# A change to a kernel

A Trainium2 kernel in raw Bass. Each change is traced through the code before it is run; then its result is given, and at the end why.

## The inputs

The reference program's inputs, by name, type and shape:

~~~text
L0_attn_x: float32 [2, 1024, 128]
L0_attn_ln1_w: float32 [128]
L0_attn_ln2_w: float32 [128]
L0_attn_time_decay: float32 [128]
L0_attn_time_first: float32 [128]
L0_attn_time_mix_k: float32 [128]
L0_attn_time_mix_v: float32 [128]
L0_attn_time_mix_r: float32 [128]
L0_attn_W_key: float32 [128, 128]
L0_attn_W_value: float32 [128, 128]
L0_attn_W_recept: float32 [128, 128]
L0_attn_W_out: float32 [128, 128]
L0_attn_time_mix_k2: float32 [128]
L0_attn_time_mix_r2: float32 [128]
L0_attn_W_key2: float32 [128, 512]
L0_attn_W_value2: float32 [512, 128]
L0_attn_W_recept2: float32 [128, 128]
L0_ffn_wg: float32 [128, 8]
L0_ffn_w1: float32 [8, 128, 512]
L0_ffn_b1: float32 [8, 512]
L0_ffn_w2: float32 [8, 512, 128]
L0_ffn_b2: float32 [8, 128]
L1_attn_qk_w: float32 [128, 128]
L1_attn_qk_b: float32 [128]
L1_attn_v_w: float32 [128, 128]
L1_attn_v_b: float32 [128]
L1_attn_hash_a: float32 [10]
L1_ffn_Wg: float32 [8, 128, 512]
L1_ffn_Wu: float32 [8, 128, 512]
L1_ffn_Wd: float32 [8, 512, 128]
~~~

## The kernel

This version passes the check below. Parts that the changes do not touch are left out, as marked.

~~~python
import math
from contextlib import ExitStack
import concourse.bass as bass
from concourse import mybir
ALU = mybir.AluOpType
ACT = mybir.ActivationFunctionType
AX = mybir.AxisListType
F32 = mybir.dt.float32
F16 = mybir.dt.float16
F32R = mybir.dt.float32r
P = 128
B, T, C = 2, 1024, 128
N = B * T
NT = N // P
CH = 512
NC = N // CH
TPC = CH // P
CPB = T // CH
E = 8
# ... lines 20 to 23 left out
HEADS = 16
DH = C // HEADS
HPG = 4
HG = HEADS // HPG
NG = B * HG
# ... lines 29 to 34 stand in the diff
RMS_EPS = 1e-6
LN_EPS = 1e-5
WKV_EPS = 1e-8
CLIP = 20.0
W_SCALE = 256.0
# ... lines 40 to 43 left out
def schedule(chunks, order):
    return [(s - p, p) for s in range(chunks + len(order) - 1) for p in order if 0 <= s - p < chunks]
def chain(eng, sem, count=None):
    count = [0] if count is None else count
    def link(ins):
        count[0] += 1
        ins.then_inc(sem, 1)
        eng.wait_ge(sem, count[0])
    return link
# ... lines 53 to 55 left out
def scale_raw(nc, pool, g, e):
# ... lines 57 to 59 left out
    if e >= 1:
        pool.wait_ge(g.w0h_ready, e)
        nc.gpsimd.tensor_tensor(g.w0l[:, e - 1, :], g.raw0[:, e - 1, :], g.w0h[:, e - 1, :], ALU.subtract)
# ... lines 63 to 65 left out
def time_mix(nc, g, a):
    with ExitStack() as ctx:
        def sb(name, shape, dt=F32):
            return ctx.enter_context(nc.sbuf_tensor(name, shape, dt))
        def sem(name):
            return ctx.enter_context(nc.semaphore(name))
        rows = sb("rows", [64, P])
# ... lines 73 to 82 left out
        ex = sb("ex", [P, 2, 3, CH])
# ... lines 84 to 90 left out
        pb = g.pb
# ... lines 92 to 96 left out
        w_in = sem("w_in")
# ... lines 98 to 117 left out
        dve_step = sem("tm_dve_step")
        block = ctx.enter_context(nc.Block())
        plan = schedule(NC, (2, 1, 0, 3, 4))
        @block.sync
        def _(sp):
            def load_x(c):
                sp.dma_start(g.x0[:, c * TPC:(c + 1) * TPC, :], a.x_tiles[:, c * TPC:(c + 1) * TPC, :]).then_inc(x_in[c], 16)
            load_x(0)
            for i, v in enumerate((a.ln1_w, a.ln2_w, a.decay, a.first, a.mix_k, a.mix_v, a.mix_r, a.mix_k2, a.mix_r2)):
                sp.dma_start(rows[i:i + 1, :], v.rearrange("(a n) -> a n", a=1)).then_inc(rows_in, 16)
            sp.dma_start(rows[B1:NCOLS, :], a.b1.rearrange("e (k p) -> (e k) p", p=P)).then_inc(rows_in, 16)
            load_x(1)
            for w, src in ((w_k, a.W_key), (w_v, a.W_value), (w_r, a.W_recept)):
                sp.dma_start(w[:, :], src).then_inc(w_in, 16)
            for c in range(2, NC):
                load_x(c)
            sp.dma_start(w_o[:, :], a.W_out).then_inc(wo_in, 16)
            for e in range(E):
                sp.dma_start(g.raw0[:, e, 0:H], a.w1[e]).then_inc(g.raw0_in[e // 2], 16)
                sp.dma_start(g.raw0[:, e, H:2 * H].rearrange("p (k c) -> p k c", k=HC),
                             a.w2[e].rearrange("(k p) c -> p k c", p=P)).then_inc(g.raw0_in[e // 2], 16)
        @block.gpsimd
        def _(pool):
# ... lines 141 to 144 left out
            nc.gpsimd.memset(g.minus_half[:, :], -0.5).then_inc(ident_ready, 1)
            pool.wait_ge(ident_ready, 3)
            for c, phase in plan:
                if phase == 0:
                    t = slice(c * TPC, (c + 1) * TPC)
                    pool.wait_ge(ms_ready, c + 1)
                    nc.gpsimd.tensor_tensor(rstd[:, t], ms[:, t], g.minus_half[:, 0:TPC], ALU.pow).then_inc(rstd_ready, 1)
# ... lines 152 to 154 left out
        def _(act):
            for c, phase in plan:
                if phase == 0:
                    act.wait_ge(x_in[c], 16)
                    for t in range(c * TPC, (c + 1) * TPC):
                        last = nc.scalar.activation(junk[:, :], g.x0[:, t, :], ACT.Square, accum_out=ss[:, t:t + 1])
# ... lines 161 to 165 left out
                if phase == 1:
                    for i in range(TPC):
# ... lines 168 to 172 left out
                        last = nc.scalar.activation(hx[:, c % 2, i, :], g.x0[:, t, :], ACT.Copy, scale=rstd[:, t:t + 1])
# ... lines 174 to 183 left out
                if phase == 3:
# ... lines 185 to 187 left out
                    nc.scalar.activation(ex[:, c % 2, 0, :], k_ps, ACT.Exp).then_inc(ex_ready, 1)
                    nc.scalar.activation(ex[:, c % 2, 1, :], k_ps, ACT.Exp,
                                         bias=g.cols[:, FIRST:FIRST + 1]).then_inc(ex_ready, 1)
                    nc.scalar.activation(ex[:, c % 2, 2, :], r_ps, ACT.Tanh, scale=0.5).then_inc(ex_ready, 1)
                    high_part(nc, act, g, c)
        @block.vector
        def _(dve):
            link = chain(dve, dve_step)
# ... lines 196 to 198 left out
            for c, phase in plan:
                h, sh = shifted(hT, c)
                if phase == 0:
                    t = slice(c * TPC, (c + 1) * TPC)
                    dve.wait_ge(ss_ready, c + 1)
                    nc.vector.tensor_scalar(ms[:, t], ss[:, t], 1.0 / C, RMS_EPS, ALU.mult, ALU.add).then_inc(ms_ready, 1)
# ... lines 205 to 220 left out
                if phase == 3:
# ... lines 222 to 244 left out
                    nc.vector.scalar_tensor_tensor(out=yT[:, c % 2, :], in0=th, scalar=1.0, in1=ektv[:, :],
                                                   op0=ALU.add, op1=ALU.mult).then_inc(y_ready, 1)
                    dve.wait_ge(y_ready, c + 1)
                if phase == 4:
                    dve.wait_ge(out_ready, c + 1)
                    nc.vector.scalar_tensor_tensor(
                        out=g.x1[:, c * TPC:(c + 1) * TPC, :].rearrange("p t c -> p (t c)"), in0=out_bank(c), scalar=0.5,
                        in1=g.x0[:, c * TPC:(c + 1) * TPC, :].rearrange("p t c -> p (t c)"),
                        op0=ALU.mult, op1=ALU.add).then_inc(x1_ready, 1)
        @block.tensor
        def _(pe):
            pe.wait_ge(ident_ready, 2)
            pe.wait_ge(rows_in, 16 * 10)
            nc.tensor.transpose(pb[:, 7, 0:NCOLS], rows[0:NCOLS, :], g.ident[0:NCOLS, 0:NCOLS]).then_inc(cols_turned, 1)
            for c, phase in plan:
# ... lines 260 to 266 left out
                if phase == 2:
                    if c == 0:
                        pe.wait_ge(w_in, 48)
# ... lines 270 to 286 left out
def channel_mix(nc, g, a, m, ctx):
    stage = Shared()
    def sb(name, shape, dt=F32):
        return ctx.enter_context(nc.sbuf_tensor(name, shape, dt))
    def sem(name):
        return ctx.enter_context(nc.semaphore(name))
# ... lines 293 to 306 left out
    stats = sb("stats2", [P, TPC, 6])
    mv = sb("mv2", [P, 2, TPC, 2])
    vare = sb("vare2", [P, 2, TPC])
    rs = sb("rs2", [P, 2, TPC])
    pb = g.pb
# ... lines 312 to 315 left out
    w_in = sem("cm_w_in")
# ... lines 317 to 328 left out
    stage.th_ready = th_ready = sem("cm_th_ready")
    val_ready = sem("cm_val_ready")
    val_used = sem("cm_val_used")
    vare_ready = sem("cm_vare_ready")
    rs_ready = sem("cm_rs_ready")
    junk_done = sem("cm_junk_done")
    stage.normed = normed = sem("cm_normed")
    dve_step = sem("cm_dve_step")
    plan = schedule(NC, (3, 2, 4, 5, 1, 0))
    def sync(sp):
        sp.dma_start(w_k[:, :], a.W_key2).then_inc(w_in, 16)
        sp.dma_start(w_v[:, :, :], a.W_value2.rearrange("(k p) c -> p k c", p=P)).then_inc(w_in, 16)
        sp.dma_start(w_r[:, :], a.W_recept2).then_inc(w_in, 16)
    def gpsimd(pool):
        for c, phase in plan:
            if phase == 0:
                t = slice(c * TPC, (c + 1) * TPC)
                pool.wait_ge(ms_ready, c + 1)
                nc.gpsimd.tensor_tensor(rstd[:, t], ms[:, t], g.minus_half[:, 0:TPC], ALU.pow).then_inc(rstd_ready, 1)
                scale_raw(nc, pool, g, NC + c)
            if phase == 4:
                pool.wait_ge(vare_ready, c + 1)
                nc.gpsimd.tensor_tensor(rs[:, c % 2, :], vare[:, c % 2, :], g.minus_half[:, 0:TPC], ALU.pow).then_inc(rs_ready, 1)
        scale_raw(nc, pool, g, E)
    def scalar(act):
        for c, phase in plan:
# ... lines 355 to 376 left out
    def vector(dve):
        link = chain(dve, dve_step)
        nc.vector.memset(hT[:, :, 0:1], 0.0).then_inc(zero_ready, 1)
        dve.wait_ge(zero_ready, 1)
        for c, phase in plan:
            h, sh = shifted(hT, c)
            rows = slice(c * TPC, (c + 1) * TPC)
            if phase == 0:
                dve.wait_ge(ss_ready, TPC * (c + 1))
                nc.vector.tensor_scalar(ms[:, rows], ss[:, rows], 1.0 / C, RMS_EPS, ALU.mult, ALU.add).then_inc(ms_ready, 1)
# ... lines 387 to 411 left out
            if phase == 4:
# ... lines 413 to 415 left out
                nc.vector.scalar_tensor_tensor(out=zc, in0=th[:, c % 2, :], scalar=1.0, in1=val_bank(c),
                                               op0=ALU.add, op1=ALU.mult).then_inc(val_used, 1)
# ... lines 418 to 427 left out
                if c >= 2:
                    dve.wait_ge(rs_ready, c - 1)
                nc.vector.tensor_scalar(vare[:, c % 2, :], mv[:, c % 2, :, 1], LN_EPS, None, ALU.add).then_inc(vare_ready, 1)
            if phase == 5:
                dve.wait_ge(rs_ready, c + 1)
# ... lines 433 to 437 left out
    def tensor(pe):
        for c, phase in plan:
# ... lines 440 to 446 left out
            if phase == 2:
                if c == 0:
                    pe.wait_ge(w_in, 48)
# ... lines 450 to 471 left out
    stage.sync = sync
    stage.gpsimd = gpsimd
    stage.scalar = scalar
    stage.vector = vector
    stage.tensor = tensor
    return stage
def route(nc, g, a, m, ctx, before, following):
    stage = Shared()
    def sb(name, shape, dt=F32):
        return ctx.enter_context(nc.sbuf_tensor(name, shape, dt))
    def sem(name):
        return ctx.enter_context(nc.semaphore(name))
# ... lines 484 to 503 left out
    pb = g.pb
# ... lines 505 to 508 left out
    w_in = sem("ro_w_in")
# ... lines 510 to 513 left out
    consts_ready = sem("ro_consts_ready")
# ... lines 515 to 524 left out
    dve_step = sem("ro_dve_step")
    def sync(sp):
        sp.dma_start(w_g[:, :], a.wg).then_inc(w_in, 16)
        sp.dma_start(b2[:, :], a.b2).then_inc(w_in, 16)
    def gpsimd(pool):
        nc.gpsimd.memset(upper[:, :], 1.0).then_inc(consts_ready, 1)
        nc.gpsimd.memset(ones[:, :], 1.0).then_inc(consts_ready, 1)
        nc.gpsimd.memset(resets[:, :, :], 1.0).then_inc(consts_ready, 1)
        nc.gpsimd.iota(rank[:, :, :], pattern=[[0, NT], [-1, E]], base=E, channel_multiplier=0,
                       allow_small_or_imprecise_dtypes=True).then_inc(consts_ready, 1)
        pool.wait_ge(consts_ready, 4)
        nc.gpsimd.affine_select(out=upper[:, :], in_=upper[:, :], compare_op=ALU.is_ge, fill=0.0,
                                base=0, pattern=[[1, P]], channel_multiplier=-1).then_inc(consts_ready, 1)
        nc.gpsimd.memset(resets[:, :, 0:1], 0.0).then_inc(consts_ready, 1)
    def scalar(act):
        for c in range(NC):
            cols = slice(c * CH, (c + 1) * CH)
# ... lines 542 to 547 left out
    def vector(dve):
        link = chain(dve, dve_step)
        following.begin_vector(dve)
        for c in range(NC):
            cols = slice(c * CH, (c + 1) * CH)
            dve.wait_ge(xh_ready, c + 1)
            nc.vector.tensor_tensor(g.xl[:, cols], xT[:, cols], g.xh[:, cols], ALU.subtract).then_inc(xl_ready, 1)
        dve.wait_ge(consts_ready, 6)
# ... lines 556 to 558 left out
        for k in range(TOPK):
# ... lines 560 to 567 left out
            if k == 0:
                link(nc.vector.scalar_tensor_tensor(out=rest[:, :, :], in0=oh, scalar=-3e38, in1=logit[:, :, :],
                                                    op0=ALU.mult, op1=ALU.add))
                src = rest
        nc.vector.tensor_tensor(gap[:, :], top[:, 1, :], top[:, 0, :], ALU.subtract).then_inc(gap_ready, 1)
# ... lines 573 to 575 left out
        link(nc.vector.tensor_tensor_scan(flat(upto), resets[:, :, :].rearrange("p e n -> p (e n)"), total_ps, 0.0,
                                          ALU.mult, ALU.add))
        link(nc.vector.tensor_tensor(flat(upto), flat(upto), total_ps, ALU.subtract))
        link(nc.vector.tensor_tensor(flat(upto), flat(upto), within_ps, ALU.add))
        link(nc.vector.scalar_tensor_tensor(out=flat(keep), in0=flat(upto), scalar=float(CAP), in1=flat(onehot),
                                            op0=ALU.is_le, op1=ALU.mult))
        dve.wait_ge(egap_ready, 1)
        link(nc.vector.tensor_scalar(esum[:, :], egap[:, :], 1.0, None, ALU.add))
# ... lines 584 to 589 left out
        nc.vector.tensor_tensor(g.gate[:, :, :], keep[:, :, 0, :], keep[:, :, 1, :], ALU.add).then_inc(gate_ready, 1)
        dve.wait_ge(gate_ready, 1)
        link(nc.vector.tensor_scalar(g.gate_down[:, :, :], g.gate[:, :, :], 1.0 / W_SCALE, None, ALU.mult))
    def tensor(pe):
        for c in range(NC):
            pe.wait_ge(before.normed, c + 1)
            if c == 1:
                pe.wait_ge(before.th_ready, NC)
            if c >= 2:
                pe.wait_ge(xh_ready, c - 1)
            for i in range(TPC):
                last = nc.tensor.transpose(tr_bank(c)[:, i * P:(i + 1) * P], g.x0[:, c * TPC + i, :], g.ident[:, :])
            last.then_inc(turned, 1)
        pe.wait_ge(w_in, 32)
# ... lines 604 to 609 left out
        pe.wait_ge(consts_ready, 6)
# ... lines 611 to 631 left out
    def take_bias(dve, c):
        rows = slice(c * TPC, (c + 1) * TPC)
        dve.wait_ge(bias_ready, c + 1)
        nc.vector.tensor_tensor(g.moe[:, rows, :].rearrange("p t c -> p (t c)"), bias_ps,
                                g.x0[:, rows, :].rearrange("p t c -> p (t c)"), ALU.add).then_inc(bias_used, 1)
        dve.wait_ge(bias_used, c + 1)
    def beside_tensor(pe, c, part):
        if part == 0 and c == 0:
            turn_gate(pe, 0)
        if part == 1:
# ... lines 642 to 644 left out
    def beside_scalar(act, c, part):
        if part == 0 and c == 0:
            take_gate(act, 0)
        if part == 1 and c < NC - 1:
            take_gate(act, c + 1)
    def beside_vector(dve, c, part):
        if part == 0:
            take_bias(dve, c)
    stage.beside_tensor = beside_tensor
    stage.beside_scalar = beside_scalar
    stage.beside_vector = beside_vector
    stage.sync = sync
    stage.gpsimd = gpsimd
    stage.scalar = scalar
    stage.vector = vector
    stage.tensor = tensor
    return stage
def experts(nc, g, a, m, ctx):
    stage = Shared()
    def sb(name, shape, dt=F32):
        return ctx.enter_context(nc.sbuf_tensor(name, shape, dt))
    def sem(name):
        return ctx.enter_context(nc.semaphore(name))
    RING = 4
    h32 = sb("h32", [P, RING, CH])
    hh = sb("hh", [P, 2, HC, CH], F16)
    b1_now = sb("b1_now", [P, HC])
    hl = sb("hl", [P, 2, HC, CH], F16)
# ... lines 673 to 684 stand in the diff
                step(0, e, c + 1)
            elif not final:
                step(0, e + 1, 0)
            if beside:
                beside(c, 0)
# ... lines 690 to 700 stand in the diff
            x = slice(c * CH, (c + 1) * CH)
            for k in range(HC):
                pe.wait_ge(hh_ready, q * HC + k + 1)
                w = slice(k * P, (k + 1) * P)
# ... lines 705 to 707 left out
        else:
            pe.wait_ge(hl_ready, q * HC + (RING + HC))
            pe.wait_ge(out_used, q + 1)
            for i in range(TPC):
                tok = slice(i * P, (i + 1) * P)
                for k in range(HC):
                    w2 = slice(H + k * P, H + (k + 1) * P)
# ... lines 715 to 721 left out
    def tensor(pe, before):
        every_expert(pe, lambda layer, e, c: step_tensor(pe, layer, e, c), lambda c, part: before.beside_tensor(pe, c, part))
# ... lines 724 to 739 left out
    def scalar(act, before):
        every_expert(act, lambda layer, e, c: step_scalar(act, layer, e, c), lambda c, part: before.beside_scalar(act, c, part))
    def vector(dve, before):
        def step(layer, e, c):
            q = e * NC + c
            if layer == 0:
# ... lines 746 to 748 left out
                for k in range(HC):
                    dve.wait_ge(hh_ready, q * HC + (k + 1 + RING))
                    nc.vector.tensor_tensor(hl[:, c % 2, k, :], h32[:, k, :], hh[:, c % 2, k, :], ALU.subtract).then_inc(hl_ready, 1)
            else:
                dve.wait_ge(out_ready, q + 3)
                for i in range(TPC):
                    t = c * TPC + i
                    last = nc.vector.scalar_tensor_tensor(
                        out=g.moe[:, t, :], in0=out_bank(c)[:, i * C:(i + 1) * C], scalar=g.gate_down_flat[:, bass.ds(e * NT + t, 1)],
# ... lines 758 to 768 stand in the diff
    stage.scalar = scalar
    stage.vector = vector
    stage.tensor = tensor
    return stage
def layer0_rest(nc, g, a):
    with ExitStack() as ctx:
# ... lines 775 to 779 left out
        ex = experts(nc, g, a, m, ctx)
        ro = route(nc, g, a, m, ctx, cm, ex)
        block = ctx.enter_context(nc.Block())
        @block.sync
# ... lines 784 to 793 stand in the diff
            ro.scalar(act)
            ex.scalar(act, ro)
        @block.vector
        def _(dve):
            cm.vector(dve)
            ro.vector(dve)
            ex.vector(dve, ro)
        @block.tensor
        def _(pe):
            cm.tensor(pe)
            ro.tensor(pe)
            ex.tensor(pe, ro)
def project(nc, g, a, m, ctx):
    stage = Shared()
    def sb(name, shape, dt=F32):
# ... lines 809 to 824 stand in the diff
    half = sb("pj_half", [P, NG * HPG])
    nsq = sb("pj_nsq", [P, NG, GT, HPG])
    qa = sb("pj_qa", [P, NG, GT, HPG])
    tmp = sb("pj_tmp", [P, NG, GT, HPG])
# ... lines 829 to 834 left out
    sc = sb("pj_sc", [P, 3, NG, HPG])
    longest = sb("pj_longest", [P, 1])
    n1 = sb("pj_n1", [P, NG, HPG])
    none = sb("pj_none", [P, 3, NG, HPG])
# ... lines 839 to 853 stand in the diff
    qkv_used = sem("pj_qkv_used")
    mx_ready = sem("pj_mx_ready")
    mxall_ready = sem("pj_mxall_ready")
    s2_ready = sem("pj_s2_ready")
    squares_ready = sem("pj_squares_ready")
    hashed_ready = sem("pj_hashed_ready")
    s_ready = sem("pj_s_ready")
# ... lines 861 to 887 stand in the diff
                                        ALU.mult).then_inc(hashed_ready, 1)
        heads = lambda buf: buf.rearrange("p g h -> p (g h)")
        clear_sides(nc, pool, m)
        pool.wait_ge(mx_ready, 1)
        nc.gpsimd.partition_all_reduce(heads(mxall[:, :, :]), heads(mx[:, :, :]), P,
                                       bass.bass_isa.ReduceOp.max).then_inc(mxall_ready, 1)
        pool.wait_ge(s2_ready, 1)
# ... lines 895 to 935 stand in the diff
                    for j, dst in enumerate((g.q, g.v)):
                        last = nc.vector.tensor_tensor(
                            dst[:, b * HG:(b + 1) * HG, t0 + i, :, :].rearrange("p g h d -> p g (h d)"),
                            qkv_ps(c)[:, i, j * C:(j + 1) * C].rearrange("p (g n) -> p g n", g=HG),
                            bcast[:, j * C:(j + 1) * C].rearrange("p (g n) -> p g n", g=HG), ALU.add)
# ... lines 941 to 945 left out
        link(nc.vector.tensor_reduce(every(nsq), rowsof(squares), AX.X, ALU.add))
        nc.vector.tensor_reduce(mx[:, :, :], nsq[:, :, :, :].rearrange("p g t h -> p g h t"), AX.X, ALU.max).then_inc(mx_ready, 1)
        dve.wait_ge(hashed_ready, NC)
        link(nc.vector.tensor_reduce(every(qa), rowsof(hashed), AX.X, ALU.add))
# ... lines 950 to 956 left out
        link(nc.vector.tensor_scalar(every(g.qbit), every(hq), 2.0, -1.0, ALU.mult, ALU.add))
# ... lines 958 to 960 left out
        for i, part in enumerate((nsq2, tmp)):
            link(nc.vector.tensor_scalar(every(part), every(part), -1.0, 0.5, ALU.mult, ALU.add))
            link(nc.vector.tensor_scalar(every(part), every(part), bcast[:, 2 * C + DH + i:2 * C + DH + i + 1], None, ALU.mult))
        link(nc.vector.tensor_tensor(every(tmp), every(tmp), every(nsq2), ALU.add))
        dve.wait_ge(s_ready, 1)
        link(nc.vector.tensor_tensor(pk[:, :, :, :], qa[:, :, :, :], per_head(sc[:, 0, :, :]), ALU.mult))
        link(nc.vector.tensor_tensor(every(pk), every(pk), every(tmp), ALU.add))
        nc.vector.tensor_scalar(every(hk), every(pk), 0.0, None, ALU.is_ge).then_inc(hk_ready, 1)
        dve.wait_ge(hk_ready, 1)
        link(nc.vector.tensor_scalar(every(g.kbit), every(hk), MASK, -MASK / 2, ALU.mult, ALU.add))
        dve.wait_ge(counts_ready, 1)
        link(nc.vector.tensor_reduce(n1[:, :, :], pb[:, 5, 0:NG * GT * HPG].rearrange("p (g t h) -> p g h t", g=NG, t=GT), AX.X, ALU.add))
        link(nc.vector.tensor_scalar(none[:, 0, :, :], n1[:, :, :], 0.0, MASK, ALU.is_equal, ALU.mult))
        link(nc.vector.tensor_scalar(none[:, 1, :, :], n1[:, :, :], float(T), MASK, ALU.is_equal, ALU.mult))
        link(nc.vector.tensor_tensor(none[:, 2, :, :], none[:, 0, :, :], none[:, 1, :, :], ALU.subtract))
# ... lines 976 to 996 stand in the diff
                    pe.wait_ge(qkv_used, c - 1)
                for i in range(TPC):
                    last = nc.tensor.matmul(qkv_ps(c)[:, i, :], xT[:, c % 2, i * P:(i + 1) * P], w_T[:, :], start=True, stop=True)
                last.then_inc(qkv_ready, 1)
# ... lines 1001 to 1007 stand in the diff
    stage.tensor = tensor
    return stage
def one_group(buf, G):
    if len(buf.shape) == 5:
        return buf[:, bass.ds(G, 1), :, :, :].rearrange("p o t h d -> p (o t h) d")
    return buf[:, bass.ds(G, 1), :, :].rearrange("p o t (h d) -> p (o t h) d", d=1)
def side_rows(buf, lo, n):
    return buf[:, :, :, lo:lo + n].rearrange("p t h d -> p (t h) d")
# ... lines 1016 to 1024 left out
def write_sides(nc, dve, g, G, qs, ks, scaled, step, ready, with_lift):
# ... lines 1026 to 1031 left out
    nc.vector.tensor_copy(side_rows(ks, 4, DH).bitcast(F32R), one_group(g.q, G)).then_inc(step, 1)
    dve.wait_ge(step, 2 * G + 1)
    nc.vector.tensor_copy(side_rows(ks, 4 + DH, DH), side_rows(ks, 4, DH))
    nc.vector.tensor_tensor(side_rows(ks, 4 + 2 * DH, DH), one_group(g.q, G), side_rows(ks, 4, DH), ALU.subtract)
    if with_lift:
        nc.vector.tensor_tensor(side_rows(qs, 3, 1), one_group(g.lift, G), side_rows(qs, 2, 1), ALU.subtract)
    nc.vector.tensor_copy(side_rows(qs, 4, DH).bitcast(F32R), flat).then_inc(step, 1)
    dve.wait_ge(step, 2 * G + 2)
    nc.vector.tensor_tensor(side_rows(qs, 4 + DH, DH), flat, side_rows(qs, 4, DH), ALU.subtract)
    nc.vector.tensor_copy(side_rows(qs, 4 + 2 * DH, DH), side_rows(qs, 4, DH)).then_inc(ready, 1)
def maxima(nc, g, a, m, ctx):
    stage = Shared()
    def sb(name, shape, dt=F32):
        return ctx.enter_context(nc.sbuf_tensor(name, shape, dt))
    def sem(name):
        return ctx.enter_context(nc.semaphore(name))
# ... lines 1048 to 1050 left out
    pb = g.pb
    place = lambda i: pb[:, 2 * i:2 * i + 2, :].rearrange("p a n -> p (a n)")
    USES = GT * HPG
    step = sem("mx_step")
# ... lines 1055 to 1060 left out
    def vector(dve):
# ... lines 1062 to 1064 left out
        with dve.If(large > 0):
            with dve.Fori(0, NG) as G:
                write_sides(nc, dve, g, G, qs, ks, scaled, step, sides_ready, False)
# ... lines 1068 to 1079 left out
    def tensor(pe):
        pe.wait_ge(m.large_ready, 1)
        large = pe.value_load(g.large[0:1, 0:1])
        with pe.If(large > 0):
            with pe.Fori(0, NG) as G:
# ... lines 1085 to 1091 left out
                for t in range(GT):
                    for h in range(HPG):
# ... lines 1094 to 1096 left out
                        part = slice(h * AUG, (h + 1) * AUG)
                        for half in range(2):
                            cols = slice(half * CH, (half + 1) * CH)
                            last = nc.tensor.matmul(place(n % 2)[:, cols], qT[part, t * P:(t + 1) * P], kT[part, cols],
                                                    start=True, stop=True)
                        last.then_inc(s_ready, 1)
    stage.vector = vector
    stage.tensor = tensor
    return stage
def attend(nc, g, a, m, ctx, following):
    stage = Shared()
    def sb(name, shape, dt=F32):
        return ctx.enter_context(nc.sbuf_tensor(name, shape, dt))
    def sem(name):
        return ctx.enter_context(nc.semaphore(name))
    qs, ks, scaled, qT, kT, va, ex = m.qs, m.ks, m.scaled, m.qT, m.kT, m.va, m.ex
# ... lines 1113 to 1115 left out
    pb = g.pb
# ... lines 1117 to 1141 left out
    def place_free(eng, G, pos, first, last):
# ... lines 1143 to 1151 left out
        if kind == "S":
            eng.wait_ge(exp_done, G * (GT * HPG) + (n + 1))
        if kind == "O" and not first:
            eng.wait_ge(o_ready, G)
        if kind == "Q" and not last:
            eng.wait_ge(qT_ready, G + 2)
        if kind == "Q" and last:
            eng.wait_ge(following.xh_ready, 1)
        if kind == "K" and not last:
            eng.wait_ge(kT_ready, G + 2)
    def take_out(dve, G, turned_ps):
# ... lines 1163 to 1166 left out
        rows = lambda buf: buf.rearrange("p t h d -> p (t h) d")
        nc.vector.tensor_tensor(
            g.ctx[:, bass.ds(G, 1), :, :, :].rearrange("p o t h d -> p (o t h) d"),
            rows(out[:, :, :, 0:DH]),
# ... lines 1171 to 1182 left out
    def sync(sp):
        for e in range(E):
            if e >= 2:
                sp.wait_ge(raw1_used, e - 1)
            for i, src in enumerate((a.Wg[e], a.Wu[e])):
                sp.dma_start(raw1[:, e % 2, i * H:(i + 1) * H], src).then_inc(raw1_in[e % 2], 16)
            sp.dma_start(raw1[:, e % 2, 2 * H:3 * H].rearrange("p (k c) -> p k c", k=HC),
                         a.Wd[e].rearrange("(k p) c -> p k c", p=P)).then_inc(raw1_in[e % 2], 16)
    def scalar(act):
        def group(G, par, first, last):
            for pos, (kind, n) in enumerate(uses):
                if kind == "S":
# ... lines 1195 to 1198 left out
                    nc.scalar.activation(ex[:, kt % 2, n % HPG, :], ring(pos), ACT.Exp).then_inc(exp_done, 1)
# ... lines 1200 to 1202 left out
    def vector(dve):
# ... lines 1204 to 1216 left out
        def split(G, par):
# ... lines 1218 to 1222 left out
            nc.vector.scalar_tensor_tensor(out=low, in0=raw, scalar=W_SCALE, in1=high, op0=ALU.mult,
                                           op1=ALU.subtract).then_inc(raw1_used, 1)
# ... lines 1225 to 1243 left out
    def tensor(pe):
# ... lines 1245 to 1263 left out
        def group(G, par, first, last_group):
            pe.wait_ge(kT_ready, G + 1)
            pe.wait_ge(qT_ready, G + 1)
            for pos, (kind, n) in enumerate(uses):
                if kind == "S":
                    kt, h = n // HPG, n % HPG
                    place_free(pe, G, pos, first, last_group)
                    part = slice(h * AUG, (h + 1) * AUG)
# ... lines 1272 to 1304 left out
    stage.sync = sync
    stage.scalar = scalar
    stage.last_out = last_out
    stage.turn_last = turn_last
    stage.vector = vector
    stage.tensor = tensor
    return stage
def feed(nc, g, a, m, ctx):
    stage = Shared()
    def sb(name, shape, dt=F32):
        return ctx.enter_context(nc.sbuf_tensor(name, shape, dt))
    def sem(name):
        return ctx.enter_context(nc.semaphore(name))
# ... lines 1318 to 1322 left out
    stats = sb("fd_stats", [P, TPC, 6])
    mv_in = sb("fd_mv_in", [P, TPC, 2])
    mv_out = sb("fd_mv_out", [P, TPC, 2])
    vare = sb("fd_vare", [P, 2, TPC])
    rs = sb("fd_rs", [P, 2, TPC])
    steps = [0]
    pb = g.pb
# ... lines 1330 to 1336 left out
    x_ready = sem("fd_x_ready")
# ... lines 1338 to 1355 left out
    dve_step = sem("fd_dve_step")
# ... lines 1357 to 1368 left out
    def wait(eng, sem, value):
        if not (isinstance(value, int) and value <= 0):
            eng.wait_ge(sem, value)
# ... lines 1372 to 1378 left out
    def norm_stats(link, mv, of):
        for i in range(TPC):
            last = nc.vector.bn_stats(stats[:, i, :], of[:, i * C:(i + 1) * C])
        link(last)
        for i in range(TPC):
            last = nc.vector.bn_aggr(mv[:, i, :], stats[:, i, :])
        link(last)
    def norm_in_stats(dve, c):
        link = chain(dve, dve_step, steps)
        b, t0, rows = c // CPB, (c % CPB) * TPC, slice(c * TPC, (c + 1) * TPC)
# ... lines 1389 to 1394 left out
        nc.vector.tensor_scalar(vare[:, 0, :], mv_in[:, :, 1], LN_EPS, None, ALU.add).then_inc(in_vare_ready, 1)
    def norm_in(dve, c):
# ... lines 1397 to 1400 left out
        last.then_inc(x_ready, 1)
    def low_x(dve, c):
        dve.wait_ge(xh_ready, c + 1)
        nc.vector.tensor_tensor(g.xl[:, c * CH:(c + 1) * CH], xT[:, :], g.xh[:, c * CH:(c + 1) * CH],
                                ALU.subtract).then_inc(xl_ready, 1)
    def turn_x(pe, c, ps):
        pe.wait_ge(x_ready, c + 1)
# ... lines 1408 to 1410 left out
    def sync(sp):
        for c in range(NC):
            sp.wait_ge(y_ready, c + 1)
            sp.dma_start(a.out_tiles[:, c * TPC:(c + 1) * TPC, :], y[:, c % 2, :, :]).then_inc(stored[c % 2], 16)
        sp.wait_ge(stored[0], 16 * (NC // 2))
        sp.wait_ge(stored[1], 16 * (NC // 2))
    def gpsimd(pool):
        nc.gpsimd.memset(eye[:, :], 0.0).then_inc(eye_ready, 1)
        pool.wait_ge(eye_ready, 1)
        nc.gpsimd.affine_select(out=eye[:, :], in_=eye[:, :], compare_op=ALU.not_equal, fill=W_SCALE,
                                base=0, pattern=[[-1, P]], channel_multiplier=1).then_inc(eye_ready, 1)
        def rsqrt_in(c):
            pool.wait_ge(in_vare_ready, c + 1)
            nc.gpsimd.tensor_tensor(rs[:, 0, :], vare[:, 0, :], g.minus_half[:, 0:TPC], ALU.pow).then_inc(in_rs_ready, 1)
        def rsqrt_out(c):
            pool.wait_ge(out_vare_ready, c + 1)
            nc.gpsimd.tensor_tensor(rs[:, 1, :], vare[:, 1, :], g.minus_half[:, 0:TPC], ALU.pow).then_inc(out_rs_ready, 1)
        rsqrt_in(0)
        rsqrt_in(1)
        for c in range(NC):
            if c >= 1:
                rsqrt_out(c - 1)
            if c < NC - 2:
                rsqrt_in(c + 2)
        rsqrt_out(NC - 1)
    def scalar(act):
# ... lines 1437 to 1445 left out
        def step(c, e, k):
# ... lines 1447 to 1454 left out
        whole(act, step, lambda c, part: take_x(act, c + 1, turn_ps) if part == 2 and c < NC - 1 else None)
        high(NC * STEPS - 1, HC - 1)
        take_sums(NC - 1)
    def vector(dve, before):
        link = chain(dve, dve_step, steps)
        def norm_out_stats(c):
            dve.wait_ge(sums_turned, c + 1)
            norm_stats(link, mv_out, sum_ps(c))
            nc.vector.tensor_scalar(vare[:, 1, :], mv_out[:, :, 1], LN_EPS, None, ALU.add).then_inc(out_vare_ready, 1)
        def norm_out(c):
# ... lines 1465 to 1467 left out
            for i in range(TPC):
                last = nc.vector.tensor_scalar(y[:, c % 2, i, :], sum_ps(c)[:, i * C:(i + 1) * C], mv_out[:, i, 0:1],
                                               rs[:, 1, i:i + 1], ALU.subtract, ALU.mult)
            last.then_inc(y_ready, 1)
        def low(n, k):
            dve.wait_ge(hh_ready, n + 1)
            wait(dve, added, n - 2)
            nc.vector.tensor_tensor(hl[:, k, :], h32[:, k % 2, :], hh[:, k, :], ALU.subtract).then_inc(hl_ready, 1)
        def step(c, e, k):
# ... lines 1477 to 1484 left out
        def beside(c, part):
            if part == 0 and c == 0:
                before.last_out(dve)
            if part == 0 and c >= 1:
                norm_out_stats(c - 1)
            if part == 1 and c < NC - 1:
                norm_in(dve, c + 1)
            if part == 2 and c >= 1:
                norm_out(c - 1)
            if part == 2 and c < NC - 1:
                low_x(dve, c + 1)
            if part == 3 and c < NC - 2:
                norm_in_stats(dve, c + 2)
        whole(dve, step, beside)
# ... lines 1499 to 1501 left out
    def tensor(pe, before):
# ... lines 1503 to 1514 left out
        def add(c, e, k, n):
            pe.wait_ge(hl_ready, n + 1)
            wd = slice(2 * H + k * P, 2 * H + (k + 1) * P)
# ... lines 1518 to 1521 left out
        def step(c, e, k):
            n = c * STEPS + e * HC + k
            x = slice(c * CH, (c + 1) * CH)
# ... lines 1525 to 1528 left out
            for ps, lo, done in ((gate_ps(k), 0, gate_ready), (up_ps(k), H, up_ready)):
                w = slice(lo + k * P, lo + (k + 1) * P)
# ... lines 1531 to 1533 left out
            if k >= LAG:
                add(c, e, k - LAG, n - LAG)
            elif isinstance(e, int) and e == 0:
                if c >= 1:
                    add(c - 1, E - 1, k - LAG + HC, n - LAG)
# ... lines 1539 to 1541 left out
            else:
                add(c, e - 1, k - LAG + HC, n - LAG)
# ... lines 1544 to 1546 left out
        def beside(c, part):
            if part == 0 and c == 0:
                before.turn_last(pe)
            if part == 0 and c >= 1:
                turn_sums(c - 1)
            if part == 2 and c < NC - 1:
                turn_x(pe, c + 1, turn_ps)
        whole(pe, step, beside)
        for k in range(HC - LAG, HC):
            add(NC - 1, E - 1, k, NC * STEPS - HC + k)
        end(NC - 1)
        turn_sums(NC - 1)
    stage.sync = sync
    stage.gpsimd = gpsimd
    stage.scalar = scalar
    stage.vector = vector
    stage.tensor = tensor
    stage.take_x = take_x
    stage.norm_in_stats = norm_in_stats
    stage.norm_in = norm_in
    stage.low_x = low_x
    stage.turn_x = turn_x
    stage.xh_ready = xh_ready
    return stage
def layer1(nc, g, a):
    with ExitStack() as ctx:
        def sb(name, shape, dt=F32):
            return ctx.enter_context(nc.sbuf_tensor(name, shape, dt))
# ... lines 1575 to 1581 left out
        m.ex = sb("ex_scores", [P, 2, HPG, T])
        m.cleared = ctx.enter_context(nc.semaphore("cleared"))
        m.large_ready = ctx.enter_context(nc.semaphore("large_ready"))
        m.hh = sb("fd_hh", [P, HC, CH], F16)
        m.hl = sb("fd_hl", [P, HC, CH], F16)
# ... lines 1587 to 1593 stand in the diff
        m.xn = g.x1[:, GT:GT + TPC, :]
        m.xT = g.x1[:, GT + TPC:GT + 2 * TPC, :].rearrange("p t c -> p (t c)")
        m.z = g.moe[:, 0:2 * TPC, :].rearrange("p (a t) c -> p a (t c)", a=2)
        m.y = g.moe[:, 2 * TPC:4 * TPC, :].rearrange("p (a t) c -> p a t c", a=2)
        pj = project(nc, g, a, m, ctx)
        mx = maxima(nc, g, a, m, ctx)
        fd = feed(nc, g, a, m, ctx)
        at = attend(nc, g, a, m, ctx, fd)
# ... lines 1602 to 1608 stand in the diff
        def _(pool):
            pj.gpsimd(pool)
            fd.gpsimd(pool)
        @block.scalar
        def _(act):
            pj.scalar(act)
# ... lines 1615 to 1617 left out
        def _(dve):
            pj.vector(dve)
# ... lines 1620 to 1623 left out
        def _(pe):
            pj.tensor(pe)
# ... lines 1626 to 1635 left out
def globals_(nc, ctx, g):
    def sb(name, shape, dt=F32):
        return ctx.enter_context(nc.sbuf_tensor(name, shape, dt))
    def sem(name):
        return ctx.enter_context(nc.semaphore(name))
    g.pb = ctx.enter_context(nc.psum_tensor("pb", [P, 8, CH], F32))
    g.x0 = sb("x0", [P, NT, C])
    g.x1 = sb("x1", [P, NT, C])
    g.ident = sb("ident", [P, P])
    g.minus_half = sb("minus_half", [P, NT])
    g.cols = sb("cols", [P, NCOLS])
    g.gate = sb("gate", [P, E, NT])
    g.gate_down = sb("gate_down", [P, E, NT])
    g.gate_down_flat = g.gate_down[:, :, :].rearrange("p e t -> p (e t)")
    g.moe = sb("moe", [P, NT, C])
    g.xh = sb("xh", [P, N], F16)
# ... lines 1652 to 1657 stand in the diff
    g.qbit = sb("qbit", [P, NG, GT, HPG])
    g.kbit = sb("kbit", [P, NG, GT, HPG])
    g.lift = sb("lift", [P, NG, GT, HPG])
    g.large = sb("large", [P, 1], mybir.dt.int32)
    g.raw0_in = [sem(f"raw0_in{i}") for i in range(E // 2)]
# ... lines 1663 to 1669 left out
def inputs(a, aps):
    (a.x, a.ln1_w, a.ln2_w, a.decay, a.first, a.mix_k, a.mix_v, a.mix_r, a.W_key, a.W_value, a.W_recept, a.W_out,
     a.mix_k2, a.mix_r2, a.W_key2, a.W_value2, a.W_recept2, a.wg, a.w1, a.b1, a.w2, a.b2, a.qk_w, a.qk_b, a.v_w, a.v_b,
     a.hash_a, a.Wg, a.Wu, a.Wd) = aps
# ... lines 1674 to 1687 left out
_OUTS = [((B, T, C), 'float32')]
def kernel(**inputs):
# ... lines 1690 to 1695 left out
    for name in _INS:
        a = _np.ascontiguousarray(inputs[name])
        arrays[f"in_{name}_dram"] = a
        args.append(nc.dram_tensor(f"in_{name}_dram", a.shape, _mybir.dt.from_np(a.dtype), kind="ExternalInput").ap())
    for i, (shape, dtype) in enumerate(_OUTS):
        dt = _mybir.dt.from_np(_np.dtype(dtype))
        args.append(nc.dram_tensor(f"out_{i}_dram", shape, dt, kind="ExternalOutput").ap())
# ... lines 1703 to 1705 left out
~~~

## The check

Each version is built for the chip and then run in the instruction-level simulator with its race detector on. The run must end, and the outputs must be finite and agree with the reference within bounds. A version can fail by a data race, a semaphore race, a deadlock, NaN or inf, wrong values, a read of memory that it has not written, or a refusal by the build. The simulator fills memory that was never written with NaN and refuses most reads of bytes that still belong to an earlier tile.

## Change 1, to the kernel above

~~~diff
--- before.py
+++ after.py
@@ -29,6 +29,7 @@
 GT = T // P
 AUG = P // HPG
 HASH = DH + 2
+NB = 2 * C + HASH
 U_HASH = 0.75
 MASK = 10000.0
 SAFE_SCORE = 60.0
@@ -673,12 +674,54 @@
     pb = g.pb
     hid_bank = lambda n: pb[:, n % RING, :]
     out_bank = lambda c: pb[:, 4 + c % 2, :]
+    stats = sb("ex_stats", [P, TPC, 6])
+    mv = sb("ex_mv", [P, 2, TPC, 2])
+    vare = sb("ex_vare", [P, 2, TPC])
+    rs = sb("ex_rs", [P, 2, TPC])
+    steps = [0]
+    vare_ready = sem("ex_vare_ready")
+    rs_ready = sem("ex_rs_ready")
+    x_ready = sem("ex_x_ready")
+    next_in = sem("ex_next_in")
+    dve_step = sem("ex_dve_step")
     hid_ready = sem("ex_hid_ready")
     b1_ready = sem("ex_b1_ready")
     hh_ready = sem("ex_hh_ready")
     hl_ready = sem("ex_hl_ready")
     out_ready = sem("ex_out_ready")
     out_used = sem("ex_out_used")
+    def norm_stats(dve, c):
+        link = chain(dve, dve_step, steps)
+        for i in range(TPC):
+            last = nc.vector.bn_stats(stats[:, i, :], g.moe[:, c * TPC + i, :])
+        link(last)
+        for i in range(TPC):
+            last = nc.vector.bn_aggr(mv[:, c % 2, i, :], stats[:, i, :])
+        link(last)
+        nc.vector.tensor_scalar(vare[:, c % 2, :], mv[:, c % 2, :, 1], LN_EPS, None, ALU.add).then_inc(vare_ready, 1)
+    def norm_rows(dve, c):
+        dve.wait_ge(rs_ready, c + 1)
+        for i in range(TPC):
+            t = c * TPC + i
+            last = nc.vector.tensor_scalar(g.x0[:, t, :], g.moe[:, t, :], mv[:, c % 2, i, 0:1], rs[:, c % 2, i:i + 1],
+                                           ALU.subtract, ALU.mult)
+        last.then_inc(x_ready, 1)
+        dve.wait_ge(x_ready, c + 1)
+    def norm_beside(dve, c, part):
+        if part == 0 and c >= 1:
+            norm_stats(dve, c - 1)
+        if part == 1 and c >= 1:
+            norm_rows(dve, c - 1)
+    def gpsimd(pool):
+        for c in range(NC):
+            pool.wait_ge(vare_ready, c + 1)
+            nc.gpsimd.tensor_tensor(rs[:, c % 2, :], vare[:, c % 2, :], g.minus_half[:, 0:TPC], ALU.pow).then_inc(rs_ready, 1)
+    def sync(sp):
+        sp.dma_start(g.w_raw[:, 0, :], a.qk_w).then_inc(next_in, 16)
+        sp.dma_start(g.w_raw[:, 1, :], a.v_w).then_inc(next_in, 16)
+        for lo, v in ((0, a.qk_b), (C, a.v_b), (2 * C, a.hash_a)):
+            sp.dma_start(g.brow[:, lo:lo + v.shape[0]], v.rearrange("(a n) -> a n", a=1)).then_inc(next_in, 16)
+        sp.wait_ge(next_in, 16 * 5)
     def chunks(step, e, final, beside=None):
         for c in range(NC):
             if c < NC - 1:
@@ -690,11 +733,11 @@
             step(1, e, c)
             if beside:
                 beside(c, 1)
-    def every_expert(eng, step, beside):
+    def every_expert(eng, step, beside, behind=None):
         chunks(step, 0, False, beside)
         with eng.Fori(1, E - 1) as e:
             chunks(step, e, False)
-        chunks(step, E - 1, True)
+        chunks(step, E - 1, True, behind)
     def step_tensor(pe, layer, e, c):
         q = e * NC + c
         if layer == 0:
@@ -758,11 +801,16 @@
                         in1=g.moe[:, t, :], op0=ALU.mult, op1=ALU.add)
                 last.then_inc(out_used, 1)
         step(0, 0, 0)
-        every_expert(dve, step, lambda c, part: before.beside_vector(dve, c, part))
+        every_expert(dve, step, lambda c, part: before.beside_vector(dve, c, part),
+                     lambda c, part: norm_beside(dve, c, part))
+        norm_stats(dve, NC - 1)
+        norm_rows(dve, NC - 1)
     def begin_vector(dve):
         dve.sem_inc(hl_ready, RING)
         dve.sem_inc(out_used, 2)
         nc.vector.tensor_scalar(b1_now[:, :], g.cols[:, B1:B1 + HC], 1.0, None, ALU.mult).then_inc(b1_ready, 1)
+    stage.gpsimd = gpsimd
+    stage.sync = sync
     stage.begin_scalar = begin_scalar
     stage.begin_vector = begin_vector
     stage.begin_tensor = begin_tensor
@@ -784,10 +832,12 @@
         def _(sp):
             cm.sync(sp)
             ro.sync(sp)
+            ex.sync(sp)
         @block.gpsimd
         def _(pool):
             cm.gpsimd(pool)
             ro.gpsimd(pool)
+            ex.gpsimd(pool)
         @block.scalar
         def _(act):
             cm.scalar(act)
@@ -809,16 +859,10 @@
         return ctx.enter_context(nc.sbuf_tensor(name, shape, dt))
     def sem(name):
         return ctx.enter_context(nc.semaphore(name))
-    NB = 2 * C + HASH
-    w_raw, w_T = m.w_raw, m.w_T
-    brow = sb("pj_brow", [1, NB])
+    w_raw, brow, w_T = g.w_raw, g.brow, m.w_T
     one_row = sb("pj_one_row", [1, P])
     ones = sb("pj_ones", [P, P])
     bcast = sb("pj_bcast", [P, NB])
-    stats = sb("pj_stats", [P, TPC, 6])
-    mv = sb("pj_mv", [P, 2, TPC, 2])
-    vare = sb("pj_vare", [P, 2, TPC])
-    rs = sb("pj_rs", [P, 2, TPC])
     xT = m.xT_project
     squares = m.squares
     hashed = g.ctx
@@ -839,15 +883,10 @@
     pb = g.pb
     tr_bank = lambda c: pb[:, c % 2, :]
     qkv_ps = lambda c: pb[:, 2 + 2 * (c % 2):4 + 2 * (c % 2), :].rearrange("p a n -> p (a n)").rearrange("p (t m) -> p t m", m=2 * C)
-    w_in = sem("pj_w_in")
-    brow_in = sem("pj_brow_in")
     ones_ready = sem("pj_ones_ready")
     w_turned = sem("pj_w_turned")
     bcast_done = sem("pj_bcast_done")
     consts_ready = sem("pj_consts_ready")
-    vare_ready = sem("pj_vare_ready")
-    rs_ready = sem("pj_rs_ready")
-    x_ready = sem("pj_x_ready")
     turned = sem("pj_turned")
     xT_ready = sem("pj_xT_ready")
     qkv_ready = sem("pj_qkv_ready")
@@ -861,27 +900,19 @@
     hk_ready = sem("pj_hk_ready")
     counts_ready = sem("pj_counts_ready")
     dve_step = sem("pj_dve_step")
-    plan = schedule(NC, (3, 2, 1, 0))
-    late_plan = schedule(NC, (2, 0, 3, 1))
+    plan = schedule(NC, (2, 1, 0))
+    late_plan = schedule(NC, (1, 2, 0))
     def of_chunk(buf, c):
         b, t0 = c // CPB, (c % CPB) * TPC
         part = buf[:, b * HG:(b + 1) * HG, t0:t0 + TPC]
         return part.rearrange("p g t h d -> p g (t h) d") if len(buf.shape) == 5 else part.rearrange("p g t h -> p g (t h)")
-    def sync(sp):
-        sp.dma_start(w_raw[:, 0, :], a.qk_w).then_inc(w_in, 16)
-        sp.dma_start(w_raw[:, 1, :], a.v_w).then_inc(w_in, 16)
-        for lo, v in ((0, a.qk_b), (C, a.v_b), (2 * C, a.hash_a)):
-            sp.dma_start(brow[:, lo:lo + v.shape[0]], v.rearrange("(a n) -> a n", a=1)).then_inc(brow_in, 16)
     def gpsimd(pool):
         nc.gpsimd.memset(one_row[:, :], 1.0).then_inc(ones_ready, 1)
         nc.gpsimd.memset(ones[:, :], 1.0).then_inc(ones_ready, 1)
         nc.gpsimd.memset(half[:, :], 0.5).then_inc(ones_ready, 1)
         pool.wait_ge(ones_ready, 3)
         for c, phase in late_plan:
-            if phase == 0:
-                pool.wait_ge(vare_ready, c + 1)
-                nc.gpsimd.tensor_tensor(rs[:, c % 2, :], vare[:, c % 2, :], g.minus_half[:, 0:TPC], ALU.pow).then_inc(rs_ready, 1)
-            if phase == 3:
+            if phase == 2:
                 pool.wait_ge(qkv_used, c + 1)
                 weights = bcast[:, 2 * C:2 * C + DH].rearrange("p (g n d) -> p g n d", g=1, n=1)
                 nc.gpsimd.tensor_tensor(of_chunk(hashed, c), of_chunk(g.q, c), weights.broadcast_to([P, HG, TPC * HPG, DH]),
@@ -895,41 +926,23 @@
         nc.gpsimd.tensor_tensor(heads(sc[:, 0, :, :]), heads(sc[:, 1, :, :]), half[:, :], ALU.pow).then_inc(s_ready, 1)
     def scalar(act):
         for c, phase in late_plan:
-            if phase == 2:
+            if phase == 1:
                 act.wait_ge(turned, c + 1)
                 if c >= 2:
                     act.wait_ge(qkv_ready, c - 1)
                 nc.scalar.activation(xT[:, c % 2, :], tr_bank(c), ACT.Copy).then_inc(xT_ready, 1)
-            if phase == 3:
+            if phase == 2:
                 act.wait_ge(qkv_used, c + 1)
                 nc.scalar.activation(of_chunk(squares, c), of_chunk(g.q, c), ACT.Square).then_inc(squares_ready, 1)
     def vector(dve):
         link = chain(dve, dve_step)
+        dve.wait_ge(w_turned, 1)
+        nc.vector.tensor_copy(w_T[:, :], pb[:, 6, 0:2 * C]).then_inc(consts_ready, 1)
+        dve.wait_ge(bcast_done, 1)
+        nc.vector.tensor_copy(bcast[:, :], pb[:, 7, 0:NB]).then_inc(consts_ready, 1)
+        dve.wait_ge(consts_ready, 2)
         for c, phase in plan:
-            rows = slice(c * TPC, (c + 1) * TPC)
-            if phase == 0:
-                for i in range(TPC):
-                    last = nc.vector.bn_stats(stats[:, i, :], g.moe[:, c * TPC + i, :])
-                link(last)
-                for i in range(TPC):
-                    last = nc.vector.bn_aggr(mv[:, c % 2, i, :], stats[:, i, :])
-                link(last)
-                nc.vector.tensor_scalar(vare[:, c % 2, :], mv[:, c % 2, :, 1], LN_EPS, None, ALU.add).then_inc(vare_ready, 1)
-            if phase == 1:
-                dve.wait_ge(rs_ready, c + 1)
-                for i in range(TPC):
-                    t = c * TPC + i
-                    last = nc.vector.tensor_scalar(g.x0[:, t, :], g.moe[:, t, :], mv[:, c % 2, i, 0:1], rs[:, c % 2, i:i + 1],
-                                                   ALU.subtract, ALU.mult)
-                last.then_inc(x_ready, 1)
-                dve.wait_ge(x_ready, c + 1)
-                if c == 0:
-                    dve.wait_ge(w_turned, 1)
-                    nc.vector.tensor_copy(w_T[:, :], pb[:, 6, 0:2 * C]).then_inc(consts_ready, 1)
-                    dve.wait_ge(bcast_done, 1)
-                    nc.vector.tensor_copy(bcast[:, :], pb[:, 7, 0:NB]).then_inc(consts_ready, 1)
-                    dve.wait_ge(consts_ready, 2)
-            if phase == 3:
+            if phase == 2:
                 b, t0 = c // CPB, (c % CPB) * TPC
                 dve.wait_ge(qkv_ready, c + 1)
                 for i in range(TPC):
@@ -976,21 +989,18 @@
         link(nc.vector.tensor_tensor(tmp[:, :, :, :], hq[:, :, :, :], per_head(none[:, 2, :, :]), ALU.mult))
         link(nc.vector.tensor_tensor(g.lift[:, :, :, :], tmp[:, :, :, :], per_head(none[:, 1, :, :]), ALU.add))
     def tensor(pe):
-        pe.wait_ge(w_in, 32)
         nc.tensor.transpose(pb[:, 6, 0:C], w_raw[:, 0, :], g.ident[:, :])
         nc.tensor.transpose(pb[:, 6, C:2 * C], w_raw[:, 1, :], g.ident[:, :]).then_inc(w_turned, 1)
         pe.wait_ge(ones_ready, 3)
-        pe.wait_ge(brow_in, 48)
         nc.tensor.matmul(pb[:, 7, 0:NB], one_row[:, :], brow[:, :], start=True, stop=True).then_inc(bcast_done, 1)
         for c, phase in plan:
-            if phase == 1:
-                pe.wait_ge(x_ready, c + 1)
+            if phase == 0:
                 if c >= 2:
                     pe.wait_ge(xT_ready, c - 1)
                 for i in range(TPC):
                     last = nc.tensor.transpose(tr_bank(c)[:, i * P:(i + 1) * P], g.x0[:, c * TPC + i, :], g.ident[:, :])
                 last.then_inc(turned, 1)
-            if phase == 2:
+            if phase == 1:
                 pe.wait_ge(consts_ready, 2)
                 pe.wait_ge(xT_ready, c + 1)
                 if c >= 2:
@@ -1001,7 +1011,6 @@
         pe.wait_ge(hk_ready, 1)
         nc.tensor.matmul(pb[:, 5, 0:NG * GT * HPG], ones[:, :], hk[:, :, :, :].rearrange("p g t h -> p (g t h)"),
                          start=True, stop=True).then_inc(counts_ready, 1)
-    stage.sync = sync
     stage.gpsimd = gpsimd
     stage.scalar = scalar
     stage.vector = vector
@@ -1587,7 +1596,6 @@
         idle = m.ex[:, :, :, :].rearrange("p a h t -> p (a h t)")
         m.xT_project, m.silu, m.h32 = (idle[:, i * 2 * CH:(i + 1) * 2 * CH].rearrange("p (a n) -> p a n", a=2) for i in range(3))
         m.sums = idle[:, 6 * CH:7 * CH]
-        m.w_raw = idle[:, 7 * CH:7 * CH + 2 * C].rearrange("p (a n) -> p a n", a=2)
         m.w_T = idle[:, 8 * CH:8 * CH + 2 * C]
         m.squares = g.x1[:, :, :].rearrange("p t c -> p (t c)").rearrange("p (g t h d) -> p g t h d", g=NG, t=GT, h=HPG)
         m.oT = g.x1[:, 0:GT, :].rearrange("p t c -> p (t c)")
@@ -1602,7 +1610,6 @@
         block = ctx.enter_context(nc.Block())
         @block.sync
         def _(sp):
-            pj.sync(sp)
             at.sync(sp)
             fd.sync(sp)
         @block.gpsimd
@@ -1652,6 +1659,8 @@
     g.xl = sb("xl", [P, N], F16)
     g.raw0_scaled = sem("raw0_scaled")
     g.w0h_ready = sem("w0h_ready")
+    g.w_raw = sb("w_raw", [P, 2, C])
+    g.brow = sb("brow", [1, NB])
     g.q = sb("q", [P, NG, GT, HPG, DH])
     g.v = sb("v", [P, NG, GT, HPG, DH])
     g.ctx = sb("ctx", [P, NG, GT, HPG, DH])
~~~

### Trace

1. Hunks in order.
- Constants: `NB = 2 * C + HASH` = 256 + 10 = 266 moves to module level.
- `experts`: new `stats`, `mv`, `vare`, `rs`, `steps`, five semaphores, `norm_stats`, `norm_rows`, `norm_beside`, `gpsimd` and `sync` (five DMAs on `next_in`).
- `every_expert`: a `behind` callback for the last expert.
- `vector`: passes `norm_beside`, then calls `norm_stats` and `norm_rows` for chunk 3.
- `layer0_rest`: SP and Pool run `ex.sync` and `ex.gpsimd`.
- `project`: the norm phases, its sync part and three input waits go; plans become (2, 1, 0) and (1, 2, 0); `w_raw` and `brow` come from `g`.
- `layer1` and `globals_`: `m.w_raw` and `pj.sync` go; `g.w_raw` (1024 B) and `g.brow` (1064 B) are added.

2. Sizes. NC = 4, TPC = 4. Growth is about 2 KiB plus 224 B for the four small `ex` buffers (96 + 64 + 32 + 32). The total cannot be formed and growth is small. Five semaphores move from one scope to another.

3. Weights. The five DMAs add 80 to `next_in`; `sp.wait_ge(next_in, 16 * 5)` is the full sum, so every engine share has landed. Only the full count is used, which suits the Trainium skill's DMA page on shared completion counts. Is PE's read in `project` ordered? SP reaches the end of the layer 0 block after that wait, and PE reads `w_raw` and `brow` in the next block. The old code carried DVE's last `g.moe` writes to its next-block `bn_stats` over the same boundary with no wait printed, so the boundary completes DVE's own earlier work and likely joins the engines. `brow` is filled at 0:128, 128:256 and 256:266, all of NB, before the matmul. Closed.

4. `project` schedule. PE: T0; M0, T1; M1, T2; M2, T3; M3. ACT: X0; X1, S0; X2, S1; X3, S2; S3. M0 needs `consts_ready` 2, which DVE gives after `w_turned` and `bcast_done`, both issued by PE before T0. X0 needs `turned` 1. M0 needs `xT_ready` 1. T2 needs `xT_ready` 1. X2 needs `qkv_ready` 1, from M0. M2 needs `qkv_used` 1, from DVE phase 2 of chunk 0. S0 and Pool's hash need `qkv_used` 1. No cycle appears. Banks 6 and 7 hold constants, 0 and 1 transposes, 2 to 5 the products. `x_ready` disappears with its producer; PE's read of `g.x0` now rests on the block boundary. Closed.

5. Pool and DVE handshake in `experts`. `norm_stats(0..3)` raises `vare_ready` to 1..4; Pool answers each with `rs_ready`; `norm_rows(c)` waits for c + 1. The last expert's DVE order after `step(0, 7, 0)`, already issued at the end of expert 6, is:
- c = 0: `step(0,7,1)`, `step(1,7,0)`.
- c = 1: `step(0,7,2)`, `norm_stats(0)`, `step(1,7,1)`, `norm_rows(0)`.
- c = 2: `step(0,7,3)`, `norm_stats(1)`, `step(1,7,2)`, `norm_rows(1)`.
- c = 3: `norm_stats(2)`, `step(1,7,3)`, `norm_rows(2)`.
- then `norm_stats(3)`, `norm_rows(3)`.
Every request precedes its wait. No deadlock.

6. Reuse of small buffers. `norm_stats(2)` rewrites `mv[:, 0]` and `vare[:, 0]`. `norm_rows(0)` had waited `rs_ready` 1, so Pool had read `vare[:, 0]`, and `dve.wait_ge(x_ready, 1)` closes the reads of `mv[:, 0]` and `rs[:, 0]`. `stats` is reused after `link(last)` on `bn_aggr`. `steps` is shared, so `dve_step` runs 1, 2, ..., 8 over four calls without restart. Closed.

7. Writes to `g.x0`. Its printed readers in this block are the route transposes and `take_bias`, the latter followed by `dve.wait_ge(bias_used, c + 1)` during expert 0. The first overwrite is in expert 7, many PE/DVE handshakes later. Closed.

8. Reads of `g.moe` in `norm_stats`. The writer is the final `scalar_tensor_tensor(out=g.moe[:, t, :] ...)` with `last.then_inc(out_used, 1)`, also on DVE. Which wait on DVE follows it before `bn_stats`? For chunk 1, `norm_rows(0)` lies between and ends with `dve.wait_ge(x_ready, 1)`, on an instruction issued later on the same strict FIFO. Chunk 2: `x_ready` 2. Chunk 3: `norm_rows(2)`, `x_ready` 3. These three are covered.

9. Chunk 0. `step(1,7,0)` is q = 28 and writes tiles 0 to 3. `beside(0, 1)` does nothing since `c >= 1` is false. Next come `step(0,7,2)` (q = 30) and `norm_stats(0)`, whose first instruction reads `g.moe[:, 0, :]`. DVE's printed waits between are on `hh_ready`, up to `30*HC + HC + RING`. Can ACT's `hh_ready` carry completion of the q = 28 write?
- PE's second layer at q waits `out_used >= q + 1`; with the seed of 2 that covers writes up to q - 2. PE work before q = 30's hidden product includes layer 1 of q = 28, which covers q = 26 only.
- The h32 reuse reaches back to DVE's `hl` work of q = 29, issued in `step(0,7,1)`, ahead of the q = 28 `moe` write.
- A chain through `out_ready` first covers q = 28 in `step(1,7,2)`, where PE waited `out_used` 31. `norm_stats(0)` comes two steps earlier.
So no printed line waits for the q = 28 write.

10. Does queue order suffice? The Trainium skill's VectorE page says the drain does not make a same-engine read-after-write safe, and names a semaphore or one intervening DVE op as removing the staleness measured on the chip. Here `HC` subtractions intervene, so the silicon would likely read right data, but the check's detector asks for an ordering. The kernel itself spends a wait even between DVE instructions: `take_bias` ends with `dve.wait_ge(bias_used, c + 1)` before DVE reads `g.moe`, and `link` does it throughout. The old read had the block boundary. The lines at the head of layer 0's branch in `vector` (three) are left out; a wait on `out_used` there would close this, but none is printed.

11. Other dependencies inside the norms: `bn_stats` to `bn_aggr` to `tensor_scalar` go through `link`; `rs` through `rs_ready`; operands are F32 in SBUF, legal on DVE and Pool. Values match the old ones, since expert 7 is the last addition to each chunk.

12. Weighing. Weights, plans, Pool handshake and buffer reuse close. One place stays open: the `bn_stats` of chunk 0 reading `g.moe` tiles 0 to 3 after DVE's q = 28 write, with nothing printed that waits for `out_used` 31. It holds on every schedule, as an absent edge. The forecast is a data race on `g.moe`; the doubt is the three unseen lines and how the detector treats intervening DVE work.

Verdict before the run: it fails with a data race (chance of passing: 34 in 100).

### Result

The version failed with a data race.

~~~text
RaceCondition: Single-core race (core 0)
READ(moe) without proper synchronization with prior op WRITE(moe) which is DVE instruction #456, but this READ is only synchronized with DVE instructions through #455.
Prior Instruction I-1484 : DVE TensorScalarPtr wait:S[ex_out_ready]>=31 out=[dt.float32@moe_set:[[2048, 128], [1, 128]]] in=[dt.float32@pb_set+2048:[[4096, 128], [1, 128]], dt.float32@gate_down_set+112:[[128, 128], [1, 1]], dt.float32@moe_set:[[2048, 128], [1, 128]]] op0=AluOpType.mult reverse0=False op1=AluOpType.add reverse1=False apply_transpose=False is_tensor_scalar_addr=False is_scalar_tensor_tensor=True is_tensor_tensor_scan=False negate_second_output=False 
Current Instruction I-1496 : DVE BNStats out=[dt.float32@ex_stats_set:[[24, 128], [1, 6]]] in=[dt.float32@moe_set:[[2048, 128], [1, 128]]] 
~~~

## Trying a fix

Step 9 found it: the READ is the first `bn_stats` of `norm_stats(0)`, DVE #456 the q = 28 write of tile 0, whose `ex_out_ready` wait is q + 3 = 31. The cure is `out_used` at 31, generally `(E - 1) * NC + c + 3`, before each chunk's reads.

~~~diff
--- before.py
+++ after.py
@@ -692,4 +692,5 @@
     out_used = sem("ex_out_used")
     def norm_stats(dve, c):
+        dve.wait_ge(out_used, (E - 1) * NC + c + 3)
         link = chain(dve, dve_step, steps)
         for i in range(TPC):
~~~

With the seed of 2, `out_used` reaches 31, 32, 33 and 34 after the last writes of chunks 0 to 3. Each such write is issued before its wait on the same queue, so no deadlock follows, and later increments are ordered after the wait. No buffer or semaphore is added. The main risk is another fault behind this one, in the moved norms or in `project` with its waits removed, but the printed lines show none. Chance of passing: 88 in 100.

The patched version passed the check.

The run confirms that the missing order between the q = 28 writes of `g.moe` and the reads of `norm_stats(0)` was the only fault the check met; the patched version was not run on a chip. The patch cures it: DVE now reads chunk 0 after its write has completed. For chunks 1 to 3 the wait repeats an order that `x_ready` already gave. The change stays whole; DVE only gives up starting `bn_stats` before that write completes. No other printed place needs mending.

## Why change 1 failed

The rule, from the message: a DVE read of bytes that an earlier DVE instruction wrote needs a wait or an explicit drain implying that write's completion, or a block boundary between the two; queue order does not count. Before the change the boundary between the two blocks protected these reads. On the chip, by the Trainium skill's VectorE page, one intervening DVE op removed the staleness measured, so with HC subtractions between likely only the checker objects.

The trace in hindsight. The forecast was right, and step 9 decided it; step 8 rightly cleared chunks 1 to 3.

Step 2 is loose to the point of being false: "Five semaphores move from one scope to another". Three move (`vare_ready`, `rs_ready`, `x_ready`); `next_in` replaces `pj_w_in` and `pj_brow_in`, and `ex_dve_step` is new beside the kept `pj_dve_step`.

The failing run settles both doubts of step 12: the three left-out lines at the head of the layer 0 branch supply no such wait, and intervening DVE work does not satisfy the detector.

To carry over. When a read moves from behind a block boundary into the pipelined loop that writes its data, find for each chunk, the first above all, a wait on the reading engine that implies the last write's completion, even if that engine did the writing.
